# A change to a kernel

A Trainium2 kernel in raw Bass. Each change is traced through the code before it is run; then its result is given, and at the end why.

## The inputs

From the reference program:

~~~python
kernel_name = 'mk_adaln_d2_jaxref_r8_0e26ff'
~~~

The reference program's inputs, by name, type and shape:

~~~text
L0_attn_x: float32 [4, 1024, 128]
L0_attn_W_in: float32 [128, 512]
L0_attn_b_in: float32 [512]
L0_attn_conv_w: float32 [256, 1, 4]
L0_attn_conv_b: float32 [256]
L0_attn_A: float32 [256, 16]
L0_attn_C: float32 [256, 16]
L0_attn_Dp: float32 [256]
L0_attn_W_out: float32 [256, 128]
L0_attn_b_out: float32 [128]
L0_ffn_w_ln1: float32 [128]
L0_ffn_Wq: float32 [128, 1024]
L0_ffn_Wkva: float32 [128, 48]
L0_ffn_Wkvb: float32 [16, 512]
L0_ffn_Wo: float32 [1024, 128]
L0_ffn_w_ln2: float32 [128]
L0_ffn_Wgate: float32 [128, 8]
L0_ffn_expert_bias: float32 [8]
L0_ffn_Wg: float32 [8, 128, 64]
L0_ffn_Wu: float32 [8, 128, 64]
L0_ffn_Wd: float32 [8, 64, 128]
L0_ffn_sWg: float32 [1, 128, 64]
L0_ffn_sWu: float32 [1, 128, 64]
L0_ffn_sWd: float32 [1, 64, 128]
L0_c: float32 [4, 128]
L0_wmod: float32 [128, 768]
L1_attn_Wd_q_w: float32 [128, 64]
L1_attn_Wd_q_b: float32 [64]
L1_attn_Wu_q_w: float32 [64, 128]
L1_attn_Wu_q_b: float32 [128]
L1_attn_Wq_r_w: float32 [64, 128]
L1_attn_Wq_r_b: float32 [128]
L1_attn_Wk_r_w: float32 [128, 128]
L1_attn_Wk_r_b: float32 [128]
L1_attn_Wd_kv_w: float32 [128, 64]
L1_attn_Wd_kv_b: float32 [64]
L1_attn_Wu_k_w: float32 [64, 128]
L1_attn_Wu_k_b: float32 [128]
L1_attn_Wu_v_w: float32 [64, 128]
L1_attn_Wu_v_b: float32 [128]
L1_attn_Wo_w: float32 [128, 128]
L1_attn_Wo_b: float32 [128]
L1_ffn_Wr: float32 [128, 8]
L1_ffn_W1: float32 [8, 128, 512]
L1_ffn_b1: float32 [8, 512]
L1_ffn_W2: float32 [8, 512, 128]
L1_ffn_b2: float32 [8, 128]
L1_ffn_fw1: float32 [128, 512]
L1_ffn_fb1: float32 [512]
L1_ffn_fw2: float32 [512, 128]
L1_ffn_fb2: float32 [128]
L1_c: float32 [4, 128]
L1_wmod: float32 [128, 768]
~~~

## The kernel

This version passes the check below. Parts that the changes do not touch are left out, as marked.

~~~python
import numpy as np
from contextlib import ExitStack, contextmanager
import concourse.bass as bass
from concourse import mybir
F32 = mybir.dt.float32
BF16 = mybir.dt.bfloat16
ALU = mybir.AluOpType
ACT = mybir.ActivationFunctionType
AX = mybir.AxisListType
B, T, D = 4, 1024, 128
N = B * T
E = 256
# ... lines 13 to 15 left out
NG = H // HG
CH = 512
LN_EPS = 1e-5
NEG = -1e30
# ... lines 20 to 33 left out
        ctx.sems = []
# ... lines 35 to 40 left out
def semaphore(nc, ctx, name):
    ctx.sems.append(nc.alloc_semaphore(name))
    return ctx.sems[-1]
def begin(nc, S, A):
    with stage(nc) as ctx:
        def sb(name, shape):
            return ctx.enter_context(nc.sbuf_tensor("b_" + name, shape, F32))
# ... lines 48 to 51 left out
        xc, sq, rows = sb("xc", [D, N]), sb("sq", [D, N]), sb("rows", [D, 128])
        ps = ctx.enter_context(nc.psum_tensor("b_ps", [D, N], F32))
# ... lines 54 to 166 left out
def layernorm(nc, S, l, kind, issue=None, absorb=False):
    shift, scale = 3 * kind, 3 * kind + 1
# ... lines 169 to 171 left out
        rows = ctx.enter_context(nc.sbuf_tensor(f"rows{l}{kind}", [D, 128], F32))
        ps = ctx.enter_context(nc.psum_tensor(f"ps_ln{l}{kind}", [D, N], F32))
# ... lines 174 to 231 left out
def rmsnorm(nc, S, src, dst, weight, name, issue=None):
    with stage(nc) as ctx:
        sq = ctx.enter_context(nc.sbuf_tensor(f"sq_{name}", [D, N], F32))
        rows = ctx.enter_context(nc.sbuf_tensor(f"rows_{name}", [D, 128], F32))
        ps = ctx.enter_context(nc.psum_tensor(f"ps_{name}", [D, N], F32))
        squared, squared_dve, meansq, root, inverted, spread = [semaphore(nc, ctx, f"{name}_{x}") for x in
# ... lines 238 to 270 left out
def recurrent(nc, S, A):
    PAD = 3
    with ExitStack() as outer:
        xconv = outer.enter_context(nc.sbuf_tensor("xconv", [128, 2, N], F32))
        sz = outer.enter_context(nc.sbuf_tensor("sz", [128, 2, N], F32))
# ... lines 276 to 280 left out
        with stage(nc) as ctx:
            ROUNDS, TOLERANCE, STEPS = 6, 1e-5, 64
            xp = ctx.enter_context(nc.sbuf_tensor("xp", [128, 2, B, PAD + T], F32))
# ... lines 284 to 470 left out
                def add(c):
                    for k, b in enumerate(ORDER):
                        dve.wait_ge(out_ready, B * c + k + 1)
                        dve.scalar_tensor_tensor(out=S.xT[:, batch(b, c)], in0=ps_o[b][:, :], scalar=S.mod[:, 0, 2, b:b + 1],
                                                 in1=S.xT[:, batch(b, c)], op0=ALU.mult, op1=ALU.add).then_inc(added, 1)
# ... lines 476 to 481 left out
def latent_weights(nc, ctx, S, A):
    def sb(name, shape):
        return ctx.enter_context(nc.sbuf_tensor("l_" + name, shape, F32))
# ... lines 485 to 489 left out
    W.loaded = semaphore(nc, ctx, "l_weights_loaded")
    W.count = 12
def load_latent_weights(sp, S, A):
    W = S.latent
    for to, x in ((W.WqnT, "Wq_nT"), (W.Wo, "Wo0")):
# ... lines 495 to 497 left out
    for to, x in ((W.Wk, "WkA"), (W.Wl, "Wkv_l"), (W.cos, "cosP"), (W.sin, "sinP"), (W.one_row, "one_row"), (W.mask, "mask_wide"),
                  (W.sums, "sums_of0")):
# ... lines 500 to 505 left out
def latent_scores(nc, S, A, xn):
    R, M, KT, NGR = 16, 17, T // 128, B * NG
    NQ, NOB, NB, PR, NFIRST = 3, 4, 3, 4, 6
    STEPS = [(c, kt, max(c * CH, kt * 128), (c + 1) * CH - max(c * CH, kt * 128)) for c in range(2) for kt in range(4 * c + 4)]
    NI = len(STEPS)
    FIRST = sum(s[0] == 0 for s in STEPS)
    DIAGONAL = [i for i, (c, kt, q0, _) in enumerate(STEPS) if q0 == kt * 128]
    ND = len(DIAGONAL)
    NORM_AT = FIRST
# ... lines 515 to 563 left out
    for n, first, last, lo, hi in edges:
        span = [n * NI + k for k in range(first, last + 1)]
        weight = [STEPS[k % NI][3] + 256 for k in span]
        total, at, share = sum(cost(u) for u in units[lo:hi]), lo, 0
# ... lines 568 to 583 left out
    with stage(nc) as ctx:
        def sb(name, shape, dt=F32):
            return ctx.enter_context(nc.sbuf_tensor("l_" + name, shape, dt))
        def sem(name):
            return semaphore(nc, ctx, "l_" + name)
        W = S.latent
        Wq, Wk, Wl, Wvo, cos, sin, one_row, mask = W.Wq, W.Wk, W.Wl, W.Wvo, W.cos, W.sin, W.one_row, W.mask
        Q = [sb(f"Q{i}", [128, 2, 2, CH]) for i in range(NQ)]
        Qh = [sb(f"Qh{i}", [128, 2, T], BF16) for i in range(2)]
        Ql = [sb(f"Ql{i}", [128, 2, T], BF16) for i in range(2)]
        K = [sb(f"K{i}", [128, T]) for i in range(2)]
        Kh = [sb(f"Kh{i}", [128, T], BF16) for i in range(2)]
        Kl = [sb(f"Kl{i}", [128, T], BF16) for i in range(2)]
        V = [sb(f"V{i}", [128, KT, M]) for i in range(B)]
# ... lines 598 to 605 left out
        m_half, m_neg = sb("m_half", [128, 2, 2, 2, KT]), [sb(f"m_neg{c}", [128, 2, 2, KT // 2]) for c in range(2)]
# ... lines 607 to 610 left out
        rows = sb("rows", [128, 128])
        squared_act, squared_dve, meansq, root, row_inverted, spread, scaled = [
            sem(x) for x in ("squared_act", "squared_dve", "meansq", "root", "row_inverted", "spread", "scaled")]
        cleared, ones_set = sem("cleared"), sem("ones_set")
# ... lines 615 to 617 left out
        st_ready, consumed, selected, pv_done = sem("st_ready"), sem("consumed"), sem("selected"), sem("pv_done")
# ... lines 619 to 627 left out
        def place(u):
# ... lines 629 to 634 left out
        def _(sp):
# ... lines 636 to 648 left out
            def spread_sums(n):
# ... lines 650 to 659 left out
                at = 64 * (n % 2)
# ... lines 661 to 672 left out
        def _(pe):
            def tile(k):
                return ps_t[:, k % NB, :]
            def emit(u):
# ... lines 677 to 681 left out
                if kind == "max":
                    _, n, qt, p, lo, w = unit
# ... lines 684 to 734 left out
            def values(n, i):
                c, kt, q0, w = STEPS[i]
                pe.wait_ge(consumed, slot["s", n, i, 1] + 1)
                if i in DIAGONAL:
                    pe.wait_ge(selected, 2 * (n * ND + DIAGONAL.index(i) + 1))
                if kt == 0 and (n or i):
                    pe.wait_ge(o_kept, 2 * n + c)
                if i == 0 and n % NG == 0:
                    pe.wait_ge(tile_freed, v_tile[n // NG] + 1)
                final = i + 1 == NI or STEPS[i + 1][0] != c
                for j in range(HG):
                    last = pe.matmul(ps_o[32 * j:32 * j + M, q0 - c * CH:CH], V[n // NG][:, kt, :],
                                     P[(2 * (n * NI + i) + j // 2) % PR][:, j % 2, 0:w], start=(kt == 0), stop=final)
                last.then_inc(pv_done, 1)
# ... lines 749 to 765 left out
            def square_sums(b):
# ... lines 767 to 770 left out
                for k in range(4):
                    for c in range(2):
                        h, q, at = 4 * (b // 2) + k, 2 * (b % 2) + c, c * CH + k * 128
# ... lines 774 to 880 left out
        def _(pool):
# ... lines 882 to 909 left out
            for n in range(NGR):
                for i, (c, kt, q0, w) in enumerate(STEPS):
                    if i in DIAGONAL:
                        for p in range(2):
                            e = 2 * (n * NI + i) + p
                            pool.wait_ge(consumed, slot["s", n, i, p] + 1)
                            pool.affine_select(P[e % PR][:, :, 0:128], P[e % PR][:, :, 0:128], [[0, 2], [1, 128]], ALU.is_ge, 0.0,
                                               base=0, channel_multiplier=-1).then_inc(selected, 1)
# ... lines 918 to 926 left out
        def _(dve):
            def scale(b):
# ... lines 929 to 941 left out
            def take(u):
# ... lines 943 to 945 left out
                if kind == "max":
                    _, n, qt, p, lo, w = unit
                    for a in range(2):
                        ps = ps_t[:, (t + a) % NB, 0:w]
                        to = m_half[:, lo // CH, a, p, qt:qt + 1]
# ... lines 951 to 974 left out
            def settle(h):
                tiles = slice(h % 2 * KT // 2, (h % 2 + 1) * KT // 2)
                dve.wait_ge(tile_freed, reduced_by[h])
                if h >= 2:
                    dve.wait_ge(m_turned, h - 1)
                dve.tensor_tensor(m_neg[h % 2][:, :, :, :], m_half[:, 0, :, :, tiles], m_half[:, 1, :, :, tiles], ALU.min).then_inc(m_ready, 1)
            def invert(n):
                dve.wait_ge(flat_loaded, 16 * (n + 1))
                dve.reciprocal(flat[n % 2][:, :], flat[n % 2][:, :]).then_inc(inverted, 1)
# ... lines 984 to 1018 left out
def head_weights(nc, ctx, S, A):
    def sb(name, shape):
        return ctx.enter_context(nc.sbuf_tensor("h_" + name, shape, F32))
# ... lines 1022 to 1025 left out
    W.loaded = semaphore(nc, ctx, "h_weights_loaded")
    W.count = 14
def load_head_weights(sp, S, A):
    W = S.head
    for to, x in ((W.Wd[:, 0, :], "Wd_q"), (W.Wd[:, 1, :], "Wd_kv"), (W.bd[0:64, :], "bd_q"), (W.bd[64:128, :], "bd_kv"),
                  (W.Wu[:, 0, :], "Wq_r1"), (W.Wu[:, 1, :], "Wu_q"), (W.Wk[:, :], "Wk_r1"), (W.Wkv[64:128, 0, :], "Wu_k"), (W.Wkv[64:128, 1, :], "Wu_v"), (W.bv[:, :], "bvG"),
                  (W.cos[:, :], "cos1"), (W.sin[:, :], "sin1"), (W.sums[:, :], "sums_of")):
        sp.dma_start(to, A[x]).then_inc(W.loaded, 16)
    sp.dma_start(W.Wo[:, :, :], A["WoG1"].rearrange("p (g d) -> p g d", g=2)).then_inc(W.loaded, 16)
def head_attention(nc, S, A):
    M, KT, NGR, MP = 9, T // 128, B * NG, 3
    QP, KP = (0, 0, 0, 1, 1, 2), (0, 1, 2, 0, 1, 0)
    D6 = 8 * len(QP)
# ... lines 1039 to 1055 stand in the diff
    for n in range(NGR):
        for i in range(NI):
            if i in TURNS and 2 * n + 1 + TURNS.index(i) < 2 * NGR:
                order.append(("turn", 2 * n + 1 + TURNS.index(i)))
# ... lines 1060 to 1062 left out
    item = {x: k for k, x in enumerate(order)}
    sums1 = nc.dram_tensor("sums1", [NGR, 128, T], F32).ap()
    inv1 = nc.dram_tensor("inverse_sums1", [NGR, HG, T], F32).ap()
    with stage(nc) as ctx:
        def sb(name, shape, dt=F32):
            return ctx.enter_context(nc.sbuf_tensor("h_" + name, shape, dt))
        def sem(name):
            return semaphore(nc, ctx, "h_" + name)
        W = S.head
        Wd, bd, Wk, Wo, bv = W.Wd, W.bd, W.Wk, W.Wo, W.bv
        G = S.heads
        ct, a_, Q, K, V, loads = G.ct, G.a, G.Q, G.K, G.V, G.loads
        bo = sb("bo", [D, B])
        P = [sb(f"P{i}", [128, 2, CH]) for i in range(PR)]
        o = [sb(f"o{i}", [128, T]) for i in range(NOB)]
        packed = [sb(f"packed{i}", [128, T]) for i in range(2)]
        inv = [sb(f"inv{i}", [128, T]) for i in range(2)]
# ... lines 1080 to 1085 stand in the diff
        m_parts = [sb(f"m_parts{c}", [128, HG, MP, KT // 2], BF16) for c in range(2)]
        m_row = [sb(f"m_row{c}", [HG * MP * KT // 2, 128], BF16) for c in range(2)]
        ps_st = [ctx.enter_context(nc.psum_tensor(f"h_ps_st{i}", [128, 2, CH], F32)) for i in range(2)]
        ps_max = ctx.enter_context(nc.psum_tensor("h_ps_max", [128, NB, CH], F32))
        ps_o = ctx.enter_context(nc.psum_tensor("h_ps_o", [128, CH], F32))
        cleared, bias_made, bias_read = sem("cleared"), sem("bias_made"), sem("bias_read")
        st_ready, consumed, pv_done, queries_made = sem("st_ready"), sem("consumed"), sem("pv_done"), sem("queries_made")
        mixed, squared, row_inverted, shifted = [sem(x) for x in ("mixed", "squared", "row_inverted", "shifted")]
        max_ready, reduced, m_made, m_chain, m_split, m_turned = [
            sem(x) for x in ("max_ready", "reduced", "m_made", "m_chain", "m_split", "m_turned")]
# ... lines 1096 to 1107 left out
        @block.sync
        def _(sp):
            def load(n):
                if n >= NBUF:
# ... lines 1112 to 1117 stand in the diff
                    lo, count = 64 * (j % 2) + D6, MP * KT // 2
                    sp.dma_start(Q[n % NBUF][lo:lo + MP, j // 2, c * CH:(c + 1) * CH].rearrange("x (k c) -> x k c", c=128),
                                 m_row[c][j * count:(j + 1) * count, :]).then_inc(m_landed[c], 16)
            def fetch_sums(n):
                sp.wait_ge(o_kept, 2 * n + 2)
                sp.dma_start(sums1[n], o[n % NOB][:, :]).then_inc(sums_stored, 16)
# ... lines 1124 to 1127 left out
            def spread_sums(n):
# ... lines 1129 to 1131 left out
                if n >= 2 * NG:
                    sp.wait_ge(normed, 2 * (n // NG - 1))
                    sp.wait_ge(consumed, item["out", n // NG - 2, 1] + 1)
                if n:
                    sp.wait_ge(o_packed, 16 * n)
                at = 32 * (n % NG)
# ... lines 1138 to 1143 stand in the diff
                place_maxima(n, 1)
                if n % NG < 2 and n // NG + 1 < B:
                    sp.wait_ge(consumed, item[("ka", "x")[n % NG], n // NG + 1, 1] + 1)
                    swap_rows(sp, S, 1 - n % NG)
# ... lines 1148 to 1154 stand in the diff
                    load(n + 2)
                if n + 1 < NGR:
                    place_maxima(n + 1, 0)
                if n == NGR - 5:
                    sp.wait_ge(mixed, (B - 1) * MIX)
# ... lines 1160 to 1164 left out
        def _(pe):
            def free_slot(x):
                if x >= 2:
                    pe.wait_ge(consumed, x - 1)
                return ps_st[x % 2]
            def product(key):
                kind, b, c = key
# ... lines 1172 to 1178 stand in the diff
                elif kind == "x":
                    pe.wait_ge(consumed, item["ct", b, c] + 1)
                    last = keys_beside_queries(pe, S, to, c)
                else:
                    last = values_beside_queries(pe, S, to, c, queries_made)
                last.then_inc(st_ready, 1)
            def output(key):
                _, b, c = key
# ... lines 1187 to 1197 stand in the diff
                    rows = slice(64 * a, 64 * a + D6)
                    pe.matmul(ps_max[:, (t + a) % NB, :], Q[n % NBUF][rows, p, qt * 128:(qt + 1) * 128],
                              K[n % NBUF][rows, p, lo:lo + CH], start=True, stop=True).then_inc(max_ready, 1)
            def turn(h):
                to = free_slot(item["turn", h])
# ... lines 1203 to 1205 left out
            def scores(n, i, p):
                c, kt = i // KT, i % KT
                to = free_slot(item["s", n, i, p])
# ... lines 1209 to 1215 left out
            def values(n, i):
                kt, b, g = i % KT, n // NG, n % NG
                pe.wait_ge(consumed, item["s", n, i, 1] + 1)
                if kt == 0 and (n or i):
                    pe.wait_ge(o_kept, 2 * n + i // KT)
                for j in range(HG):
                    last = pe.matmul(ps_o[32 * j:32 * j + M, :], V[b % 2][:, kt, g * HG + j, :],
                                     P[(2 * (n * NI + i) + j // 2) % PR][:, j % 2, :], start=(kt == 0), stop=(kt == KT - 1))
                last.then_inc(pv_done, 1)
            def normalise(kind, b, half):
                to = free_slot(item[kind, b])[:, :, :].rearrange("p a c -> p (a c)")
                pieces = range(2 * half, 2 * half + 2)
                if kind == "center":
                    last = center_batch(pe, S, to, b, (half,))
                elif kind == "rows":
                    pe.wait_ge(squared, b - 1)
                    last = batch_rows(pe, S, to, sq[b % 2], pieces)
                else:
                    pe.wait_ge(row_inverted, b - 1)
                    last = batch_spread(pe, S, to, rows[b % 2], pieces)
                if half:
                    last.then_inc(st_ready, 1)
            def idle_products(count):
                for _ in range(count):
                    pe.matmul(ps_o[:, 0:128], S.ident[:, :], W.cos[:, 0:128], start=True, stop=True)
# ... lines 1241 to 1247 stand in the diff
                  .then_inc(spread_last, 1)
            def out_last(c, last):
                cols = slice(c * CH, (c + 1) * CH)
                if last:
                    pe.wait_ge(normed_last, 2 * (c + 1))
                    pe.matmul(ps_max[:, 1 + c, :], Wo[:, 1, :], o[(NGR - 1) % NOB][:, cols], start=False, stop=True).then_inc(out_made, 1)
                else:
                    pe.wait_ge(normed, 2 * B)
                    pe.matmul(ps_max[:, 1 + c, :], Wo[0:96, 0, :], packed[(B - 1) % 2][0:96, cols], start=True, stop=False)
            def ln_center(to, b, c):
                pe.matmul(to, S.center[:, :], S.xT[:, batch(b, c)], start=True, stop=True).then_inc(ln_made, 1)
            def ln_center_early(b, c):
                k = 2 * b + c
# ... lines 1261 to 1267 stand in the diff
                q, h = 2 * (b % 2) + c, 4 * (b // 2)
                for k in range(4):
                    last = pe.matmul(to[32 * q:32 * q + 32, 0:128], S.mean_sel[:, h + k, :], ln_sq[b][:, c * CH + k * 128:c * CH + (k + 1) * 128],
                                     start=(start and k == 0), stop=(stop and k == 3))
                return last
            def ln_spread_rows(to, b):
                for k in range(4):
                    for c in range(2):
                        q, h = 2 * (b % 2) + c, 4 * (b // 2) + k
                        last = pe.matmul(to[:, c * CH + k * 128:c * CH + (k + 1) * 128], S.spread[32 * q:32 * q + 32, h, :],
                                         rows[b // 3][32 * q:32 * q + 32, :], start=True, stop=True)
                last.then_inc(ln_spread, 1)
# ... lines 1280 to 1286 stand in the diff
                    normalise(*NORM_AT[u], 0)
                elif u - 1 in NORM_AT:
                    normalise(*NORM_AT[u - 1], 1)
                else:
                    idle_products(2)
# ... lines 1292 to 1325 stand in the diff
                        out_last(0, False)
                        out_last(0, True)
                    if n == NGR - 1 and i in LN_AT:
# ... lines 1329 to 1334 left out
            pe.wait_ge(consumed, len(order))
# ... lines 1336 to 1365 left out
        def _(act):
            def evict(key):
                kind, b, c = key
                x, cols = item[key], slice(c * CH, (c + 1) * CH)
                ps = ps_st[x % 2][:, :, :].rearrange("p a c -> p (a c)")
# ... lines 1371 to 1377 stand in the diff
                elif kind == "x":
                    move_keys_queries(act, S, ps, c, consumed)
                elif kind == "y":
                    act.wait_ge(queries_made, 2 * (b - 1) + c + 1)
                    move_values_queries(act, S, ps, b, c, consumed)
                else:
                    if b:
                        act.wait_ge(joined, 2 * b)
                    act.activation(moved[:, cols], ps[:, 0:CH], ACT.Identity, bias=bo[:, b:b + 1], scale=S.mod[:, 1, 2, b:b + 1]).then_inc(consumed, 1)
# ... lines 1387 to 1456 left out
        def _(pool):
# ... lines 1458 to 1468 left out
            def split(h):
# ... lines 1470 to 1479 left out
                pool.tensor_tensor(part[:, :, 2, :], rest[:, :, :], part[:, :, 1, :], ALU.subtract).then_inc(m_split, 1)
            split(0)
            for n in range(NGR):
# ... lines 1483 to 1490 left out
                    join(n // NG - 1)
                if n % NG == 0 and b < B:
                    mix_turn(pool, S, b, 1, mixed, (b - 1) * MIX)
# ... lines 1494 to 1499 stand in the diff
                    mix_turn(pool, S, b, 0, mixed, (b - 1) * MIX)
                    pool.wait_ge(consumed, item["y", b, 1] + 1)
            for c in range(2):
                norm(B - 1, c)
        @block.vector
        def _(dve):
            dve.wait_ge(W.loaded, 16 * W.count)
# ... lines 1507 to 1511 left out
            def invert(n):
                dve.wait_ge(flat_loaded, 16 * (n + 1))
                dve.reciprocal(flat[n % 2][:, :], flat[n % 2][:, :]).then_inc(inverted, 1)
            def normalise(kind, b):
                if kind == "rows":
                    dve.wait_ge(consumed, item[kind, b] + 1)
                    dve.reciprocal(rows[b % 2][0:64, :], rows[b % 2][0:64, :]).then_inc(row_inverted, 1)
                elif kind == "spread":
                    dve.wait_ge(st_ready, item[kind, b] + 1)
                    dve.scalar_tensor_tensor(out=S.hT[:, batch(b)], in0=xc[b % 2][:, :], scalar=S.mod[:, 1, 1, b:b + 1],
                                             in1=ps_st[item[kind, b] % 2][:, :, :].rearrange("p a c -> p (a c)"),
# ... lines 1523 to 1529 stand in the diff
            def divide_last(c):
                n, cols = NGR - 1, slice(c * CH, (c + 1) * CH)
                dve.wait_ge(spread_last, c + 1)
                if c == 0:
                    dve.wait_ge(normed, 2 * (B - 1))
                dve.reciprocal(inv[B % 2][:, cols], ps_max[:, 0, :]).then_inc(normed_last, 1)
                dve.wait_ge(normed_last, 2 * c + 1)
                dve.tensor_tensor(o[n % NOB][:, cols], o[n % NOB][:, cols], inv[B % 2][:, cols], ALU.mult).then_inc(normed_last, 1)
# ... lines 1538 to 1540 left out
            def ln_move(b, c):
# ... lines 1542 to 1544 left out
                dve.tensor_copy(S.hT[:, batch(b, c)], ps_max[:, 2, :]).then_inc(ln_moved, 1)
                dve.wait_ge(ln_moved, 2 * b + c + 1)
                dve.tensor_tensor(ln_sq[b][:, c * CH:(c + 1) * CH], S.hT[:, batch(b, c)], S.hT[:, batch(b, c)], ALU.mult).then_inc(ln_squared_early, 1)
            def ln_scale(k, b, ps):
# ... lines 1549 to 1568 stand in the diff
            divide_last(0)
            for c in range(2):
                ln_move(1, c)
            join_last(0)
# ... lines 1573 to 1584 left out
NT = N // 128
X = 8
def route_weights(nc, ctx, S):
    W = S.route = State()
    W.Wg, W.bias, W.number = [ctx.enter_context(nc.sbuf_tensor("r0_" + x, [D, n], F32)) for x, n in (("W", 32), ("bias", X), ("number", X))]
    W.loaded = semaphore(nc, ctx, "r0_loaded")
    W.count = 5
# ... lines 1592 to 1598 left out
def route(nc, S, A, src, comb):
    name = "r0_"
    with stage(nc) as ctx:
        def sb(n, shape, dt=F32):
            return ctx.enter_context(nc.sbuf_tensor(name + n, shape, dt))
        def sem(n):
            return semaphore(nc, ctx, name + n)
        W = S.route
        Wg, bias, number, loaded = W.Wg, W.bias, W.number, W.loaded
# ... lines 1608 to 1616 left out
        parts = sb("parts", [128, NT, 3, X], BF16)
        ps_x = ctx.enter_context(nc.psum_tensor(name + "ps_x", [128, 2, CH], F32))
        ps_s = ctx.enter_context(nc.psum_tensor(name + "ps_s", [128, 2, CH], F32))
        ps = ctx.enter_context(nc.psum_tensor(name + "ps", [128, NT // B, 128], F32))
# ... lines 1621 to 1682 left out
        def _(dve):
# ... lines 1684 to 1689 left out
            def over(x):
# ... lines 1691 to 1720 left out
            link(dve.tensor_copy(parts[:, :, 1, :], rest[:, :, :]))
            link(dve.tensor_tensor(parts[:, :, 2, :], rest[:, :, :], parts[:, :, 1, :], ALU.subtract))
            dve.drain().then_inc(weighed, 1)
def head_state(nc, ctx, S):
# ... lines 1725 to 1731 stand in the diff
    G.u, G.ct = [W2[:, k * T:(k + 1) * T] for k in range(2)], W2[:, 2 * T:3 * T]
    G.parts = [W2[:, 3 * T:3 * T + 3 * T // 2].bitcast(BF16).rearrange("p (x t) -> p x t", x=3), sb("parts1", [128, 3, T], BF16)]
# ... lines 1734 to 1744 stand in the diff
        eng.dma_start(G.b[u][k:128:4, :], G.a[u][k ^ 2:128:4, :]).then_inc(G.swapped[u], 16)
# ... lines 1746 to 1752 stand in the diff
    eng.wait_ge(done, at + 2)
    eng.tensor_tensor(a[:, :], a[:, :], t[:, :], ALU.add).then_inc(done, 1)
# ... lines 1755 to 1773 stand in the diff
    to, parts, at = (G.q1, G.k1)[u][b], G.parts[u], 0
    for k in (3, 2, 1):
        part = parts[:, 0:k, :] if u else parts[:, 3 - k:4 - k, :].broadcast_to([128, k, T])
        eng.dma_start(to[at:at + k].rearrange("n p t -> p n t"), part).then_inc((G.q_stored, G.k_stored)[u], 16)
        at += k
def load_part(eng, S, n, u):
    G = S.heads
    eng.wait_ge((G.q_stored, G.k_stored)[u], 48 * (n // NG + 1))
    src, to = (G.q1, G.k1)[u][n // NG], (G.Q, G.K)[u][n % G.NBUF]
    for a in range(2):
        row = (n % NG) * 32 + 16 * a
        eng.dma_start(to[64 * a:64 * a + 48, :, :].rearrange("x p t -> x (p t)"),
                      src[:, row:row + 16, :].rearrange("n (r p) t -> n r (p t)", p=2)).then_inc(G.loads[n % G.NBUF], 16)
def keys_beside_queries(pe, S, ps, c):
    G, W, cols = S.heads, S.head, slice(c * CH, (c + 1) * CH)
# ... lines 1789 to 1791 left out
    G, W, cols = S.heads, S.head, slice(c * CH, (c + 1) * CH)
    pe.matmul(ps[:, CH:2 * CH], W.Wu[:, 1, :], G.ct[0:64, cols], start=True, stop=True).then_inc(queries_made, 1)
    for t in range(4):
        last = pe.matmul(ps[:, t * 128:(t + 1) * 128], G.ct[64:128, c * CH + t * 128:c * CH + (t + 1) * 128], W.Wkv[64:128, 1, :],
                         start=True, stop=True)
    return last
def move_keys_queries(act, S, ps, c, freed):
    G, cols = S.heads, slice(c * CH, (c + 1) * CH)
# ... lines 1800 to 1802 left out
    G, cols = S.heads, slice(c * CH, (c + 1) * CH)
    act.activation(G.V[b % 2][:, c * 4:c * 4 + 4, :, 0:8], ps[:, 0:CH].rearrange("p (k h d) -> p k h d", h=H, d=8), ACT.Identity)
    act.activation(G.u[0][:, cols], ps[:, CH:2 * CH], ACT.Identity, bias=S.vec("Wu_q_b")).then_inc(freed, 1)
def center_batch(pe, S, ps, b, halves=range(2)):
    for c in halves:
        last = pe.matmul(ps[:, c * CH:(c + 1) * CH], S.center[:, :], S.xT[:, batch(b, c)], start=True, stop=True)
    return last
def batch_rows(pe, S, ps, sq, pieces=range(4)):
# ... lines 1811 to 1815 left out
def batch_spread(pe, S, ps, rows, pieces=range(4)):
# ... lines 1817 to 1821 left out
def gated_weights(nc, ctx, S):
    NP = X // 2
    def sb(name, shape, dt=F32):
        return ctx.enter_context(nc.sbuf_tensor("g_" + name, shape, dt))
# ... lines 1826 to 1830 left out
    W.loaded = semaphore(nc, ctx, "g_loaded")
    W.count = 6
def load_gated_weights(sp, S, A):
    W = S.gated
    for to, x in ((W.Wg, "Wg"), (W.Wu, "Wu")):
# ... lines 1836 to 1840 left out
def gated_experts(nc, S, A, xn, comb):
    NC = N // CH
    NP = X // 2
    STEPS = NC * NP
    W, G, HW = S.gated, S.heads, S.head
    shift, scale = 0, 1
    guests = []
    for b in range(2):
        at = (2 * b + 2) * NP
# ... lines 1850 to 1855 left out
    for at, x, b in guests:
        calls.setdefault(at, []).append((x, b))
    with stage(nc) as ctx:
        def sb(name, shape, dt=F32):
            return ctx.enter_context(nc.sbuf_tensor("g_" + name, shape, dt))
        def sem(name):
            return semaphore(nc, ctx, "g_" + name)
        def psum(name, count=2):
            return [ctx.enter_context(nc.psum_tensor(f"g_{name}{i}", [128, CH], F32)) for i in range(count)]
        act_g, prod = [[sb(f"{x}{i}", [128, CH]) for i in range(2)] for x in ("act", "prod")]
        xc, sq, rows = sb("xc", [D, T]), sb("sq", [D, T]), sb("rows", [D, 128])
# ... lines 1867 to 1870 left out
        guest_ready, guest_freed, queries_made, squared, inverted, shifted, mixed = [
# ... lines 1872 to 1874 left out
        def _(pool):
            for i in range(2):
                pool.memset(G.V[i][:, :, :, 8:9], 1.0).then_inc(G.ones_set, 1)
            pool.wait_ge(G.ones_set, 2)
            for i in range(G.NBUF):
                pool.memset(G.K[i][32:64, :, :], 1.0).then_inc(G.ones_set, 1)
                pool.memset(G.K[i][96:128, :, :], 1.0).then_inc(G.ones_set, 1)
            pool.wait_ge(G.ones_set, 2 * G.NBUF + 2)
            pool.memset(S.zero[:, :], 0.0).then_inc(S.zero_set, 1)
            pool.wait_ge(HW.loaded, 16 * HW.count)
            for u in (1, 0):
# ... lines 1886 to 1891 stand in the diff
            clear_rows(sp, S)
            sp.wait_ge(G.ones_set, 2 * G.NBUF + 2)
# ... lines 1894 to 1902 stand in the diff
        @block.tensor
        def _(pe):
            def up(x):
# ... lines 1906 to 2009 left out
        def _(dve):
# ... lines 2011 to 2030 left out
            def invert(b):
                dve.wait_ge(guest_freed, index["rows", b] + 1)
                dve.reciprocal(rows[0:64, :], rows[0:64, :]).then_inc(inverted, 1)
# ... lines 2034 to 2051 left out
def row_scratch(nc, ctx, S):
    S.y_rows = nc.dram_tensor("y_rows", [2 * N + X * CAP, D], F32).ap()
    S.zero = ctx.enter_context(nc.sbuf_tensor("zero", [128, T], F32))
    S.rows_cleared, S.zero_set = semaphore(nc, ctx, "rows_cleared"), semaphore(nc, ctx, "zero_set")
    S.rows_count = 2 * N // T
# ... lines 2057 to 2060 left out
def capacity_weights(nc, ctx, S):
    def sb(name, shape):
        return ctx.enter_context(nc.sbuf_tensor("c_" + name, shape, F32))
# ... lines 2064 to 2066 left out
    W.loaded, W.fb_loaded, W.experts_loaded = [semaphore(nc, ctx, "c_" + x) for x in ("loaded", "fb_loaded", "experts_loaded")]
# ... lines 2068 to 2079 left out
def capacity_experts(nc, S, A):
# ... lines 2081 to 2088 left out
    ITEMS = [("fb", c) for c in range(NEARLY)] + [("e", e) for e in range(X)] + [("fb", c) for c in range(NEARLY, NC)]
    item = {x: k for k, x in enumerate(ITEMS)}
    x_rows = nc.dram_tensor("x_rows", [N, D], F32).ap()
    f_mask = nc.dram_tensor("f_mask", [1, N], BF16).ap()
    with stage(nc) as ctx:
        def sb(name, shape, dt=F32):
            return ctx.enter_context(nc.sbuf_tensor("c_" + name, shape, dt))
        def psum(name):
            return ctx.enter_context(nc.psum_tensor("c_" + name, [128, CH], F32))
        def sem(name):
            return semaphore(nc, ctx, "c_" + name)
        C = S.capacity
        W1, W2, Wr, b2, table, loaded, fb_loaded, experts_loaded = C.W1, C.W2, C.Wr, C.b2, C.table, C.loaded, C.fb_loaded, C.experts_loaded
        number, first, behind, iota, tokens, spill, start = [table[:, lo:lo + n] for lo, n in (
            (0, X), (X, X), (2 * X, 128), (2 * X + 128, 128), (2 * X + 256, 2 * KN), (2 * X + 384, ST), (2 * X + 384 + ST, 1))]
        ones = sb("ones", [128, NT])
        rows = sb("rows", [128, NT * D])
        G = rows[:, 0:ST * D].rearrange("p (j d) -> p j d", d=D)
# ... lines 2107 to 2115 left out
        elig, count, over, slot = [sb(x, [128, X, NT]) for x in ("elig", "count", "over", "slot")]
        base, s, rest = sb("base", [128, X]), sb("s", [128, 2, NT]), sb("rest", [128, 2, NT])
# ... lines 2118 to 2129 left out
        set_, rows_turned, rows_kept, rows_stored = [sem(x) for x in ("set", "rows_turned", "rows_kept", "rows_stored")]
# ... lines 2131 to 2163 left out
        def _(pe):
# ... lines 2165 to 2213 left out
            def invert(q):
                if q == 0:
                    pe.wait_ge(rows_kept, NT // 4)
                    pe.wait_ge(weighted, NV - 2)
                pe.wait_ge(hot_made, q + 1)
                for m in range(q * KN // NBLK, (q + 1) * KN // NBLK):
                    last = pe.matmul(ps_t[0][:, 0:NV * ST], hot_p[:, m, :], J[:, m, :, :].rearrange("p v j -> p (v j)"), start=(m == 0), stop=(m == KN - 1))
                last.then_inc(inverted, 1)
# ... lines 2222 to 2484 left out
    S = State()
    with ExitStack() as ctx:
        S.xT = ctx.enter_context(nc.sbuf_tensor("xT_sb", [D, N], F32))
        S.hT = ctx.enter_context(nc.sbuf_tensor("hT", [D, N], F32))
        S.vecs = ctx.enter_context(nc.sbuf_tensor("vecs_sb", [D, NVEC], F32))
        S.mod = ctx.enter_context(nc.sbuf_tensor("mod", [D, 2, 6, B], F32))
        S.mean = ctx.enter_context(nc.sbuf_tensor("mean_mat", [D, D], F32))
        S.mean_sel = ctx.enter_context(nc.sbuf_tensor("mean_sel_sb", [D, 8, 32], F32))
        S.spread = ctx.enter_context(nc.sbuf_tensor("spread_sb", [D, 8, D], F32))
        S.ident = ctx.enter_context(nc.sbuf_tensor("ident_sb", [D, D], F32))
        S.ident_bf = ctx.enter_context(nc.sbuf_tensor("ident_bf", [D, D], BF16))
        S.center = ctx.enter_context(nc.sbuf_tensor("center_mat", [D, D], F32))
        S.eps = ctx.enter_context(nc.sbuf_tensor("eps", [D, 1], F32))
# ... lines 2498 to 2611 left out
~~~

## The check

Each version is built for the chip and then run in the instruction-level simulator with its race detector on. The run must end, and the outputs must be finite and agree with the reference within bounds. A version can fail by a data race, a semaphore race, a deadlock, NaN or inf, wrong values, a read of memory that it has not written, or a refusal by the build. The simulator fills memory that was never written with NaN and refuses most reads of bytes that still belong to an earlier tile.

## Change 1, to the kernel above

~~~diff
--- before.py
+++ after.py
@@ -1039,17 +1039,44 @@
     NI, NPAIR = 2 * KT, KT * HG
     HALF = NPAIR // 2
     LEAD, TURNS, INVERT_AT = 8, (6, 14), 8
-    NB, PR, NBUF, NOB, NLOAD, MIX = 3, 4, 4, 4, 4, 16
+    NB, PR, NBUF, NOB, NLOAD, MIX, DMIX = 3, 4, 4, 4, 4, S.heads.MIX, S.heads.DMIX
+    DIFFERENCES = {5: (2, 0), 7: (3, 0), 13: (6, 0)}
     PROJECT = [(x, c) for x in ("ka", "ct", "x", "y") for c in range(2)]
-    AT, SKIP = {}, set()
+    AT = {}
     for b in range(1, B):
         for k, (x, c) in enumerate(PROJECT):
             AT[(b - 1) * NG + k // 4, (1, 3, 9, 11)[k % 4]] = (x, b, c)
-            SKIP.add(((b - 1) * NG + k // 4, (5, 7, 13, 15)[k % 4]))
     for b in range(B - 1):
-        SKIP |= {((b + 1) * NG + g, i) for g in (2, 3) for i in (5,)}
         AT[(b + 1) * NG + 2, 2] = ("out", b, 0)
         AT[(b + 1) * NG + 3, 2] = ("out", b, 1)
+    for n in range(NGR - 1):
+        for i, (qt, p) in DIFFERENCES.items():
+            AT[n, i] = ("d", n + 1, 4 * qt + 2 * p)
+    pairs, plan = [], {}
+    for n in range(NGR):
+        pairs += [(n, u) for u in range(NPAIR) if not (n and (u // 4, u // 2 % 2) in DIFFERENCES.values() and u % 2)]
+    number = {x: k for k, x in enumerate(pairs)}
+    behind = {("d", n, u): number[n, u] for n, u in pairs if ("d", n, u) in AT.values()}
+    before = {}
+    for k, key in enumerate(key for _, key in sorted(AT.items()) if key[0] == "d"):
+        before[key] = k
+    settled = {(n, c): number[n, NPAIR // 2 * (c + 1) - 1 if (n, NPAIR // 2 * (c + 1) - 1) in number else NPAIR // 2 * (c + 1) - 2] + 1
+               for n in range(NGR) for c in range(2)}
+    given = HALF + LEAD
+    for n in range(NGR):
+        until = number.get((n + 1, 0), len(pairs)) + (HALF + LEAD - len(DIFFERENCES) + 1 if n + 1 < NGR else 0)
+        steps = range(NI) if n + 1 < NGR else range(4)
+        places = []
+        for i in steps:
+            places.append((n, i, "first" if (n, i - 1) in AT else "second"))
+            places.append((n, i, "third"))
+            if (n, i) in AT:
+                places.append((n, i, "fourth"))
+        first = given
+        for k, place in enumerate(places):
+            upto = first + -(-(until - first) * (k + 1) // len(places))
+            plan[place] = range(given, upto)
+            given = upto
     NORM = [(x, b) for x in ("center", "rows", "spread") for b in (2, 3)]
     NORM_AT = {2 * k: x for k, x in enumerate(NORM)}
     order = NORM + [("turn", 0)]
@@ -1080,6 +1107,8 @@
         xc, sq, rows = o[NOB - 2:], inv, [sb(f"rows{b}", [D, 128]) for b in range(2)]
         flat = [sb(f"flat{i}", [128, HG * T // 128]) for i in range(2)]
         moved = sb("moved", [D, T])
+        G.Kd = [sb(f"Kd{i}", [128, 2, CH], BF16) for i in range(2)]
+        above = [S.zero[:, :].rearrange("p (a c) -> p a c", a=2), sb("above", [128, 2, CH])[:, :, :]]
         m_half = sb("m_half", [128, 2, HG, KT])
         m_neg = [sb(f"m_neg{c}", [128, HG, KT // 2]) for c in range(2)]
         m_rest = [sb(f"m_rest{c}", [128, HG, KT // 2]) for c in range(2)]
@@ -1112,6 +1141,8 @@
                     sp.wait_ge(pv_done, (n - NBUF + 1) * NI)
                 load_part(sp, S, n, 1)
                 load_part(sp, S, n, 0)
+                sp.wait_ge(consumed, max([item[x] for x in item if x[0] == "d" and x[1] == n - 2], default=-1) + 1)
+                load_difference(sp, S, n)
             def place_maxima(n, c):
                 sp.wait_ge(consumed, item["turn", 2 * n + c] + 1)
                 for j in range(HG):
@@ -1138,6 +1169,7 @@
                 sp.dma_start(inv[n // NG % 2][at:at + 32, :], inv1[n].unsqueeze(1).broadcast_to([HG, 8, T])).then_inc(inv_loaded, 16)
                 sp.dma_start(packed[n // NG % 2][at:at + 32, :], sums1[n].rearrange("(j r) t -> j r t", r=32)[:, 0:8, :]).then_inc(o_packed, 16)
             place_maxima(0, 0)
+            load_difference(sp, S, 1)
             for n in range(NGR):
                 if n:
                     fetch_sums(n - 1)
@@ -1148,7 +1180,8 @@
                 if n:
                     spread_sums(n - 1)
                 if n % NG == 1 and n // NG + 1 < B:
-                    keep_parts(sp, S, n // NG + 1, 1, mixed, n // NG * MIX + MIX // 2)
+                    keep_parts(sp, S, n // NG + 1, 1, mixed, n // NG * MIX + DMIX - 4)
+                    keep_difference(sp, S, n // NG + 1, mixed, n // NG * MIX + DMIX)
                 if n % NG == 2 and n // NG + 1 < B:
                     keep_parts(sp, S, n // NG + 1, 0, mixed, n // NG * MIX + MIX)
                 if n + 2 < NGR:
@@ -1172,7 +1205,15 @@
                 to = free_slot(item[key])[:, :, :].rearrange("p a c -> p (a c)")
                 if kind == "ka" and b >= 2:
                     pe.wait_ge(shifted, b - 1)
-                if kind == "ct":
+                if kind == "d":
+                    n, qt, p = b, c // 4, c // 2 % 2
+                    pe.wait_ge(loads[n % NBUF], 16 * NLOAD * (n // NBUF + 1))
+                    pe.wait_ge(G.kd_loads[n % 2], 32 * ((n + 1) // 2))
+                    for a in range(2):
+                        rows = slice(64 * a, 64 * a + D6)
+                        last = pe.matmul(to[:, a * CH:(a + 1) * CH], Q[n % NBUF][rows, p, qt * 128:(qt + 1) * 128], G.Kd[n % 2][rows, p, :],
+                                         start=True, stop=True)
+                elif kind == "ct":
                     last = pe.matmul(to[:, 0:CH], Wd[:, :, :].rearrange("d x i -> d (x i)"), S.hT[:, batch(b, c)], start=True, stop=True)
                 elif kind == "ka":
                     last = pe.matmul(to[:, 0:CH], Wk[:, :], S.hT[:, batch(b, c)], start=True, stop=True)
@@ -1187,11 +1228,12 @@
                 to = free_slot(item[key])
                 pe.wait_ge(normed, 2 * (b + 1))
                 pe.matmul(to[:, 0, :], Wo[:, 0, :], packed[b % 2][:, c * CH:(c + 1) * CH], start=True, stop=True).then_inc(st_ready, 1)
-            def maxima(n, u):
+            def maxima(k):
+                n, u = pairs[k]
                 if u == 0:
                     pe.wait_ge(loads[n % NBUF], 16 * NLOAD * (n // NBUF + 1))
                 qt, p, lo = u // 4, (u // 2) % 2, (u % 2) * CH
-                t = 2 * (n * NPAIR + u)
+                t = 2 * k
                 if t + 2 > NB:
                     pe.wait_ge(reduced, t + 2 - NB)
                 for a in range(2):
@@ -1241,7 +1283,7 @@
             def spread_last_sums(c):
                 pe.wait_ge(o_kept, 2 * (NGR - 1) + c + 1)
                 if c == 0:
-                    pe.wait_ge(reduced, 2 * NPAIR * NGR)
+                    pe.wait_ge(reduced, 2 * len(pairs))
                 else:
                     pe.wait_ge(normed_last, 2)
                 pe.matmul(ps_max[:, 0, :], W.sums[:, :], o[(NGR - 1) % NOB][:, c * CH:(c + 1) * CH], start=True, stop=True)\
@@ -1261,7 +1303,7 @@
                 if k:
                     pe.wait_ge(ln_moved, k)
                 else:
-                    pe.wait_ge(reduced, 2 * NPAIR * NGR)
+                    pe.wait_ge(reduced, 2 * len(pairs))
                     pe.wait_ge(joined, 2 * (B - 2))
                 ln_center(ps_max[:, 2, :], b, c)
             def ln_mean_rows(to, b, c, start, stop):
@@ -1280,7 +1322,7 @@
             pe.wait_ge(W.loaded, 16 * W.count)
             pe.matmul(ps_o[:, 0:1], Wo[:, 0, :], bv[:, 0:1], start=True, stop=True).then_inc(bias_made, 1)
             for u in range(HALF):
-                maxima(0, u)
+                maxima(u)
                 if u == 0:
                     pe.wait_ge(cleared, 1)
                 if u in NORM_AT:
@@ -1292,34 +1334,28 @@
             idle_products(12)
             turn(0)
             for u in range(HALF, HALF + LEAD):
-                maxima(0, u)
+                maxima(u)
                 idle_products(2)
-            pairs = iter(range(HALF + LEAD, NGR * NPAIR))
-            def next_maxima():
-                v = next(pairs, None)
-                if v is not None:
-                    maxima(v // NPAIR, v % NPAIR)
+            def next_maxima(n, i, place):
+                for k in plan.get((n, i, place), ()):
+                    maxima(k)
             for n in range(NGR):
                 for i in range(NI):
                     if i in TURNS and 2 * n + 1 + TURNS.index(i) < 2 * NGR:
                         turn(2 * n + 1 + TURNS.index(i))
                     key = AT.get((n, i))
-                    follows = (n, i - 1) in AT
                     scores(n, i, 0)
-                    if follows:
-                        next_maxima()
+                    next_maxima(n, i, "first")
                     scores(n, i, 1)
-                    if not follows and (n, i) not in SKIP:
-                        next_maxima()
+                    next_maxima(n, i, "second")
                     if n + i:
                         values(n if i else n - 1, (i - 1) % NI)
-                    next_maxima()
+                    next_maxima(n, i, "third")
                     if key and key[0] == "out":
                         output(key)
-                        next_maxima()
                     elif key:
                         product(key)
-                        next_maxima()
+                    next_maxima(n, i, "fourth")
                     if n == NGR - 1 and i == KT + 1:
                         spread_last_sums(0)
                     if n == NGR - 1 and i == NI - 3:
@@ -1371,7 +1407,13 @@
                 act.wait_ge(st_ready, sum(k[0] != "turn" for k in order[:x]) + 1)
                 if b >= 2 and kind in ("ka", "x", "y"):
                     act.wait_ge(mixed, MIX * (b - 1))
-                if kind == "ct":
+                if kind == "d":
+                    if before[key] == 0:
+                        act.wait_ge(S.rows_cleared, 16 * S.rows_count)
+                    elif before[key] >= 2:
+                        act.wait_ge(reduced, 2 * [behind[x] for x in before if before[x] == before[key] - 2][0] + 2)
+                    act.activation(above[before[key] % 2].rearrange("p a c -> p (a c)"), ps, ACT.Relu).then_inc(consumed, 1)
+                elif kind == "ct":
                     act.activation(ct[:, cols], ps[:, 0:CH], ACT.Identity, bias=bd[:, 0:1]).then_inc(consumed, 1)
                 elif kind == "ka":
                     act.activation(a_[1][:, cols], ps[:, 0:CH], ACT.Identity, bias=S.vec("Wk_r_b")).then_inc(consumed, 1)
@@ -1494,6 +1536,7 @@
                 if n % NG == 1 and b < B:
                     pool.wait_ge(consumed, item["x", b, 1] + 1)
                     mix_split(pool, S, b, 1, mixed, (b - 1) * MIX)
+                    mix_split_difference(pool, S, b, mixed, (b - 1) * MIX)
                 if n + 1 < NGR:
                     split(2 * n + 2)
                 if n % NG == 1 and b < B:
@@ -1523,7 +1566,7 @@
                                              op0=ALU.mult, op1=ALU.mult).then_inc(consumed, 1)
             def settle(n, c):
                 h, tiles = 2 * n + c, slice(c * KT // 2, (c + 1) * KT // 2)
-                dve.wait_ge(reduced, 2 * NPAIR * n + 2 * HALF * (c + 1))
+                dve.wait_ge(reduced, 2 * settled[n, c])
                 if h >= 2:
                     dve.wait_ge(m_split, h - 1)
                 dve.tensor_tensor(m_neg[c][:, :, :], m_half[:, 0, :, tiles], m_half[:, 1, :, tiles], ALU.min).then_inc(m_made, 1)
@@ -1549,20 +1592,32 @@
                 dve.wait_ge(ln_spread, k + 1)
                 dve.scalar_tensor_tensor(out=S.hT[:, batch(b)], in0=S.hT[:, batch(b)], scalar=S.mod[:, 1, 4, b:b + 1],
                                          in1=ps, op0=ALU.mult, op1=ALU.mult).then_inc(ln_scaled, 1)
-            for n in range(NGR):
-                for u in range(NPAIR):
-                    qt, p, half = u // 4, (u // 2) % 2, u % 2
-                    if n >= 2 and u == INVERT_AT:
-                        invert(n - 2)
-                    for a in range(2):
-                        t = 2 * (n * NPAIR + u) + a
-                        dve.wait_ge(max_ready, t + 1)
-                        dve.tensor_reduce(m_half[:, half, 2 * p + a, qt:qt + 1], ps_max[:, t % NB, :], AX.X, ALU.max, negate=True)\
-                           .then_inc(reduced, 1)
-                    if n == 0 and u - 3 in NORM_AT:
-                        normalise(*NORM_AT[u - 3])
-                    if u % HALF == HALF - 1:
-                        settle(n, u // HALF)
+            for k, (n, u) in enumerate(pairs):
+                qt, p, half = u // 4, (u // 2) % 2, u % 2
+                if n >= 2 and u == INVERT_AT:
+                    invert(n - 2)
+                d = item.get(("d", n, u))
+                for a in range(2):
+                    t, to = 2 * k + a, m_half[:, half, 2 * p + a, qt:qt + 1]
+                    if d is not None and a == 0:
+                        dve.wait_ge(consumed, d + 1)
+                    dve.wait_ge(max_ready, t + 1)
+                    if d is None:
+                        dve.tensor_reduce(to, ps_max[:, t % NB, :], AX.X, ALU.max, negate=True).then_inc(reduced, 1)
+                    else:
+                        over = above[before["d", n, u] % 2][:, a, :]
+                        dve.tensor_tensor_reduce(out=over, in0=ps_max[:, t % NB, :], in1=over, scale=-1.0, scalar=-NEG,
+                                                 op0=ALU.add, op1=ALU.min, accum_out=to).then_inc(reduced, 1)
+                if n == 0 and u - 3 in NORM_AT:
+                    normalise(*NORM_AT[u - 3])
+                for c in range(2):
+                    if k + 1 == settled[n, c]:
+                        settle(n, c)
+                        if n == 0:
+                            for qt, p in DIFFERENCES.values():
+                                if qt // (KT // 2) == c:
+                                    dve.wait_ge(m_made, c + 1)
+                                    dve.memset(m_half[:, 1, 2 * p:2 * p + 2, qt:qt + 1], -NEG)
             invert(NGR - 2)
             for c in range(2):
                 ln_move(0, c)
@@ -1725,7 +1780,7 @@
     def sb(name, shape, dt=F32):
         return ctx.enter_context(nc.sbuf_tensor("h_" + name, shape, dt))
     G = S.heads = State()
-    G.KT, G.NBUF, G.MIX = T // 128, 4, 16
+    G.KT, G.NBUF, G.MIX, G.DMIX = T // 128, 4, 21, 13
     W1 = S.capacity.W1[:, :, :, :].rearrange("p e f i -> p (e f i)")
     W2 = S.capacity.W2[:, :, :, :].rearrange("p e f i -> p (e f i)")
     G.a, G.b = [[W1[:, k * T:(k + 1) * T] for k in (2 * x, 2 * x + 1)] for x in range(2)]
@@ -1734,11 +1789,13 @@
     G.Q = [sb(f"Q{i}", [128, 2, T], BF16) for i in range(G.NBUF)]
     G.K = [sb(f"K{i}", [128, 2, T], BF16) for i in range(G.NBUF)]
     G.V = [sb(f"V{i}", [128, G.KT, H, 9]) for i in range(2)]
-    G.ones_set, G.q_stored, G.k_stored = [semaphore(nc, ctx, "h_" + x) for x in ("ones_set", "q_stored", "k_stored")]
+    G.ones_set, G.q_stored, G.k_stored, G.kd_stored = [semaphore(nc, ctx, "h_" + x) for x in ("ones_set", "q_stored", "k_stored", "kd_stored")]
+    G.kd_loads = [semaphore(nc, ctx, f"h_kd_loads{i}") for i in range(2)]
     G.loads = [semaphore(nc, ctx, f"h_loads{i}") for i in range(G.NBUF)]
     G.swapped = [semaphore(nc, ctx, f"h_swapped{i}") for i in range(2)]
     G.q1 = nc.dram_tensor("q1_parts", [B, 6, 128, T], BF16).ap()
     G.k1 = nc.dram_tensor("k1_parts", [B, 6, 128, T], BF16).ap()
+    G.kd1 = nc.dram_tensor("kd1_parts", [B, 6, 128, CH], BF16).ap()
 def swap_rows(eng, S, u):
     G = S.heads
     for k in range(4):
@@ -1746,7 +1803,7 @@
 def mix_turn(eng, S, b, u, done, base):
     G, W = S.heads, S.head
     a, t = G.a[u], G.b[u]
-    at = base + (1 - u) * (G.MIX // 2)
+    at = base + (1 - u) * G.DMIX
     eng.wait_ge(G.swapped[u], 64 * (b + 1))
     eng.tensor_tensor(a[:, :], a[:, :], W.cos[:, :], ALU.mult).then_inc(done, 1)
     eng.tensor_tensor(t[:, :], t[:, :], W.sin[:, :], ALU.mult).then_inc(done, 1)
@@ -1755,19 +1812,53 @@
 def mix_split(eng, S, b, u, done, base):
     G = S.heads
     a, w, parts = G.a[u], G.u[u], G.parts[u]
-    at = base + (1 - u) * (G.MIX // 2)
+    at = base + (1 - u) * G.DMIX
     eng.wait_ge(done, at + 3)
     eng.tensor_tensor(a[:, :], a[:, :], w[:, :], ALU.add).then_inc(done, 1)
+    at += 4
+    if u:
+        eng.wait_ge(done, at)
+        eng.tensor_tensor(G.b[1][:, 0:CH], a[:, CH:T], a[:, 0:CH], ALU.subtract).then_inc(done, 1)
+        at += 1
     if b:
         eng.wait_ge((G.q_stored, G.k_stored)[u], 48 * b)
-    eng.wait_ge(done, at + 4)
+    if u == 0:
+        eng.wait_ge(G.kd_stored, 48 * (b + 1))
+    eng.wait_ge(done, at)
     eng.tensor_copy(parts[:, 0, :], a[:, :]).then_inc(done, 1)
-    eng.wait_ge(done, at + 5)
+    eng.wait_ge(done, at + 1)
     eng.tensor_tensor(a[:, :], a[:, :], parts[:, 0, :], ALU.subtract).then_inc(done, 1)
-    eng.wait_ge(done, at + 6)
+    eng.wait_ge(done, at + 2)
     eng.tensor_copy(parts[:, 1, :], a[:, :]).then_inc(done, 1)
-    eng.wait_ge(done, at + 7)
+    eng.wait_ge(done, at + 3)
     eng.tensor_tensor(parts[:, 2, :], a[:, :], parts[:, 1, :], ALU.subtract).then_inc(done, 1)
+def mix_split_difference(eng, S, b, done, base):
+    G = S.heads
+    d, parts, at = G.b[1][:, 0:CH], G.parts[0], base + 9
+    if b:
+        eng.wait_ge(G.q_stored, 48 * b)
+    eng.wait_ge(done, at)
+    eng.tensor_copy(parts[:, 0, 0:CH], d).then_inc(done, 1)
+    eng.wait_ge(done, at + 1)
+    eng.tensor_tensor(d, d, parts[:, 0, 0:CH], ALU.subtract).then_inc(done, 1)
+    eng.wait_ge(done, at + 2)
+    eng.tensor_copy(parts[:, 1, 0:CH], d).then_inc(done, 1)
+    eng.wait_ge(done, at + 3)
+    eng.tensor_tensor(parts[:, 2, 0:CH], d, parts[:, 1, 0:CH], ALU.subtract).then_inc(done, 1)
+def keep_difference(eng, S, b, done, count):
+    G = S.heads
+    eng.wait_ge(done, count)
+    at = 0
+    for k in (3, 2, 1):
+        eng.dma_start(G.kd1[b][at:at + k].rearrange("n p t -> p n t"), G.parts[0][:, 0:k, 0:CH]).then_inc(G.kd_stored, 16)
+        at += k
+def load_difference(eng, S, n):
+    G = S.heads
+    eng.wait_ge(G.kd_stored, 48 * (n // NG + 1))
+    for a in range(2):
+        row = (n % NG) * 32 + 16 * a
+        eng.dma_start(G.Kd[n % 2][64 * a:64 * a + 48, :, :].rearrange("x p t -> x (p t)"),
+                      G.kd1[n // NG][:, row:row + 16, :].rearrange("n (r p) t -> n r (p t)", p=2)).then_inc(G.kd_loads[n % 2], 16)
 def keep_parts(eng, S, b, u, done, count):
     G = S.heads
     eng.wait_ge(done, count)
@@ -1886,6 +1977,8 @@
                 mix_turn(pool, S, 0, u, mixed, 0)
                 pool.wait_ge(guest_freed, index[("y1", "x1")[u], 0] + 1)
                 mix_split(pool, S, 0, u, mixed, 0)
+                if u:
+                    mix_split_difference(pool, S, 0, mixed, 0)
         @block.sync
         def _(sp):
             load_head_weights(sp, S, A)
@@ -1894,9 +1987,10 @@
             for u in (1, 0):
                 sp.wait_ge(guest_freed, index[("x1", "ka")[u], 0] + 1)
                 swap_rows(sp, S, u)
-            keep_parts(sp, S, 0, 1, mixed, G.MIX // 2)
+            keep_parts(sp, S, 0, 1, mixed, G.DMIX - 4)
             load_part(sp, S, 0, 1)
             load_part(sp, S, 1, 1)
+            keep_difference(sp, S, 0, mixed, G.DMIX)
             keep_parts(sp, S, 0, 0, mixed, G.MIX)
             load_part(sp, S, 0, 0)
             load_part(sp, S, 1, 0)
~~~

### Trace

1. Hunks in order.
 - Constants: `MIX` 16→21, new `DMIX`=13, `DIFFERENCES`, `pairs`/`number`/`behind`/`before`/`settled`/`plan`; `SKIP` is gone.
 - SBUF: `G.Kd` (2×[128,2,512] bf16), `above` (`S.zero` plus one new 4 KiB tile).
 - sync: `load_difference` in `load` and before the loop; `keep_difference` at n%NG==1.
 - PE: product kind "d" into `ps_st`, `maxima(k)` by pair index, new placement, waits on `reduced` at 2*len(pairs).
 - Act: Relu eviction of "d". Pool: `mix_split_difference`. DVE: settle count, `tensor_tensor_reduce`, a memset of `m_half`.
 - State: DRAM `kd1`, semaphores `kd_stored`, `kd_loads`; the mix functions recounted; the gated stage issues the batch 0 work.

2. Sizes. `V` is split with h=H, d=8 over 128 columns, so H=16. `2*p+a`, with p and a each 0 or 1, matches HG=4. So NG=4, NGR=16, KT=8, NI=16, NPAIR=32, HALF=16. The d steps 5, 7, 13 do not collide with AT steps 1, 3, 9, 11, 2.

3. Algebra. For u even, lo=0, and `Kd` holds k_hi−k_lo from `a[:, CH:T], a[:, 0:CH], ALU.subtract`. S_lo+relu(q·(k_hi−k_lo)) is the elementwise maximum of both halves. Negated and reduced by min from 1e30 it gives −max over both halves, the same value that the even and odd pairs gave together after the min in `settle`, if scale multiplies the sum. The Trainium skill does not say where this builder applies `scale`; the written form is consistent only with that reading. The odd half keeps 1e30, so the min in `settle` takes half 0.

4. Mixed counts. u=1: turn 3, add →4, difference →5, copy 6, subtract 7, copy 8, subtract 9. `mix_split_difference` starts at base+9 and ends at 13=DMIX. u=0 starts at base+13: 3+1+4 → 21=MIX. `keep_parts` for u=1 waits DMIX−4=9, `keep_difference` 13, u=0 21. All agree. The subtract into `G.b[1]` is waited (at=5) before `a` is overwritten.

5. Can `parts[0]` be overwritten early? The difference waits `q_stored` 48*b for the previous batch's queries. `mix_split` u=0 then waits `G.kd_stored, 48 * (b + 1)`, three DMAs of 16 each. `G.b[1]` is next written by `swap_rows` in the next batch, on the sync queue after its wait for base+13. Closed.

6. Kd layout. Stores k=3,2,1 give parts 0,1,2,0,1,0 = KP. The load puts 6×8 rows at 64a..64a+47; the matmul reads 64a:64a+D6 with D6=48. Every read byte is loaded. `kd_loads`: n=1 wants 32 on slot 1, n=2 32 on slot 0, n=3 64 on slot 1, n=15 32*8 on slot 1 (n=1,3,..,15 are eight loads). The reload of n waits for all "d" items of n−2; n=2 waits 0, harmless. `load_difference(sp, S, 1)` runs before the loop.

7. Is a `kd_stored` wait met by other increments? load(3) waits 48 after batch 1's stores are issued. The first 48 were already waited on by `load_difference(1)` in the same queue, so it stays unambiguous. load(4) at n=2 waits 96, the full total.

8. Pair numbers. n=0: 0..31. Later n have 29: offsets u=8→8, 12→11, 15→13, 24→22, 31→28. len = 32+15*29 = 467. `settled` for n=1: 32+14=46 and 61. `reduced` gains exactly 2 per pair, and the banks 2k, 2k+1 mod 3 match on PE and DVE.

9. Deadlock question A: `maxima(k+1)` waits `reduced` 2k+1, so pair k must be reduced, which needs its "d" evicted. n=0: 30 pairs over 39 places. Before the product at (0,5), 14 places give up to 35; pair (1,8) is 40. Before (0,7): 24+ceil(30*19/39)=39, against 43. Before (0,13): at most 54, and (1,24) is 54. Middle trip n=2, 35 places, 29 pairs, given=number(3,0)−7: (3,8) is given+15, (3,12) given+18, (3,24) given+29; issued before the products are 10, 15, 25. No cycle.

10. Question B: Act's eviction waits for `reduced` of the slot two back. d2 at (0,13) waits pair 40; issued by then are pairs up to 24+ceil(30*34/39)=51. d3 at (1,5) waits pair 43. d4 at (1,7) waits pair 54, issued at n=1's first place. d5 at (1,13) waits pair 69, issued below 80. Middle n=2: the (2,13) product needs given+15, issued given+25. Last: (14,13) has the same shape. Step 15 spreads seven pairs over nine places, reaching 467.

11. Question C: the turns. turn(2n+1) at (n,6) needs pair (n,31)=given+6; at least 11 are issued. turn(2n+2) at (n,14) needs (n+1,15)=given+20; at least ceil(29*31/35)=26. DVE's `invert(n-2)` at u=8 needs `fetch_sums`, first in the sync loop body. Pool's `mix_split` u=0 at n=2 waits for `keep_difference`, behind `spread_sums(0)`, which needs the inversion at (2,8), issued near (1,7), before turn(5) at (2,6). It clears.

12. `above`. Slot 0 is `S.zero`; its DMA readers finish by `act.wait_ge(S.rows_cleared, 16 * S.rows_count)`. Slot 1 is fresh. A rewrite waits `2*behind+2`, both halves. DVE waits `consumed, d + 1` before reading. Whether a later stage needs zeros in `S.zero` is in left-out lines; the printed clear runs only in the gated stage.

13. The memset of `m_half[:, 1, ...]` has no increment. It follows a wait on `m_made` c+1 (the settle read). Its reader, settle(1,c), waits for `reduced` increments made by later DVE instructions; the skill calls VectorE strict FIFO, and the printed `move_values_queries` similarly publishes a first activation by the second's increment. No n≥1 pair writes those cells.

14. Operands: `tensor_tensor_reduce` takes one PSUM and one SBUF input, fp32, in place at identical addresses; the skill allows one PSUM tensor input. Pool touches SBUF only. Each "d" matmul fills one bank of `ps_st`, K=48 from partition 0 or 64. `st_ready` is incremented by the common `last.then_inc`. Growth is 4 KiB for Kd and 4 KiB for `above`; the total cannot be formed. The `order` append and Act's calls of `evict` are left out; both were keyed by AT before.

15. Weighing: no fault on the printed lines. The riskiest new access is Act's Relu write into `above` while DVE may still read it, closed by `act.wait_ge(reduced, 2 * [behind[x] ...][0] + 2)`. Residual risk lies in SBUF space and in the reduce instruction's semantics. The forecast is a pass.

Verdict before the run: it passes the check (chance of passing: 77 in 100).

### Result

The version passed the check. It also gave the right result on a Trainium2 chip.

## Why change 1 passed

A near version deadlocked:

~~~text
DeadlockException: Deadlock detected!
simulate(): machine quiescent with 53 timeline(s) still parked — deadlock:
  core 0 I-13638: parked on SemWait { wait: SyncWait { sync_type: semaphore, id: 125, ant_name: Some("h_mixed"), wait_mode: sem_ge_imm, wait_value: Some(13), wait_reg: None }, receive_overhead_ns: 0 }
  core 0 I-14933: parked on SemWait { wait: SyncWait { sync_type: semaphore, id: 139, ant_name: Some("h_m_landed0"), wait_mode: sem_ge_imm, wait_value: Some(192), wait_reg: None }, receive_overhead_ns: 29 }
  core 0 I-19347: parked on SemWait { wait: SyncWait { sync_type: semaphore, id: 121, ant_name: Some("h_st_ready"), wait_mo
~~~

From that version to this one:

~~~diff
--- before.py
+++ after.py
@@ -1537,4 +1537,5 @@
                     pool.wait_ge(consumed, item["x", b, 1] + 1)
                     mix_split(pool, S, b, 1, mixed, (b - 1) * MIX)
+                    mix_split_difference(pool, S, b, mixed, (b - 1) * MIX)
                 if n + 1 < NGR:
                     split(2 * n + 2)
~~~

The easiest place to break is the `mixed` ladder for batch b=1 in the attention stage. Its base is 0. `mix_turn` for u=1 gives 3, and `mix_split` for u=1 brings it to 9. Only the four increments of `mix_split_difference(pool, S, b, mixed, (b - 1) * MIX)` reach 13. `keep_difference(sp, S, n // NG + 1, mixed, n // NG * MIX + DMIX)` waits for 13 at n=1. The u=0 half starts at 13 through `at = base + (1 - u) * G.DMIX` and ends at 21, the value of `MIX`.

The near version lacks that one Pool call, and its message shows I-13638 parked on `h_mixed` at 13. By the code, Pool's `mix_turn` for u=0 can add two (9 to 11) and then waits for `at+2` = 15, so 13 never comes. Sync stays in front of `place_maxima(n + 1, 0)` for n+1=2. Each group adds 4×16=64 to `m_landed[0]`, so the parked wait for 192 on `h_m_landed0` is likely PE's wait for group 2. The `h_st_ready` wait likely follows from it.

The rule comes from the code and the message: a wait needs a producer that brings the count there without depending on the waiter. The passing run also gave the right result on the chip.

The trace in hindsight. Step 4 decided it: its recount 5, 9, 13, 21 is the ladder that the near version breaks.

Step 11 is false at n=0: "needs pair (n,31)=given+6". There `given` is 24 and pair (0,31) has index 31, so given+7. Likewise "(n+1,15)=given+20" is index 45, so given+21. The bounds still hold: 12 and 27 pairs have been issued there. Its "at least 11 are issued" is also false at n=15, where only seven pairs remain; all seven are issued in steps 0 to 3, and the needed given+6 is the last of them.

Step 13 leaned partly on an analogy with passing code, though the reader waits for increments of later DVE instructions. Step 3 guessed where `scale` applies. Steps 12 and 14 left later uses of `S.zero`, the space total, the `order` append and the `evict` calls to left-out lines. The result settles the outcome of these doubts.

To carry over. When a change inserts increments in the middle of a shared semaphore ladder and shifts its constants, check that every stage which waits for the new values also issues the new producer for each batch, ahead of any instruction that waits beyond them.
